# A change to a kernel

A Trainium2 kernel in raw Bass. Each change is traced through the code before it is run; then its result is given, and at the end why.

## The inputs

The reference program's inputs, by name, type and shape:

~~~text
x: float32 [32, 32, 256]
itok_B_1_198: int32 [32]
itok_B_0_7: int32 [32]
L0_cond_weights: float32 [200, 32, 32]
L0_ffn_ln1_w: float32 [256]
L0_ffn_ln2_w: float32 [256]
L0_ffn_wq: float32 [256, 2048]
L0_ffn_wk: float32 [256, 512]
L0_ffn_wv: float32 [256, 512]
L0_ffn_wo: float32 [2048, 256]
L0_ffn_gate_w: float32 [32, 256]
L0_ffn_bias_e: float32 [32]
L0_ffn_weg: float32 [32, 256, 128]
L0_ffn_weu: float32 [32, 256, 128]
L0_ffn_wed: float32 [32, 128, 256]
L0_ffn_wsg: float32 [256, 128]
L0_ffn_wsu: float32 [256, 128]
L0_ffn_wsd: float32 [128, 256]
L1_cond_weights: float32 [8, 32, 32]
L1_ffn_U: float32 [8, 256, 64]
L1_ffn_V: float32 [8, 64, 256]
L1_ffn_W1: float32 [256, 256]
L1_ffn_b1: float32 [256]
L1_ffn_W2: float32 [256, 8]
L1_ffn_b2: float32 [8]
~~~

## The kernel

This version passes the check below. Parts that the changes do not touch are left out, as marked.

~~~python
import numpy as np
import concourse.bass as bass
from concourse import mybir
from contextlib import ExitStack
B, S, H = 32, 32, 256
TOK = B * S
P = 128
NT = TOK // P
BT = P // S
HC = H // P
HQ, HKV, D = 16, 4, 128
GQ = HQ // HKV
NPAIR = HKV // 2
FR = D // 2
NC = 2
CT = NT // NC
CW = TOK // NC
E, K, I = 32, 4, 128
NSUB = 8
R = 64
KR = NSUB * R
MOE_TILES = TOK * K // P + E
EPS = 1e-6
NORM_MIN = 1e-12
THETA = 10000.0
SM_SCALE = float(1.0 / np.sqrt(np.float32(D)))
MASKED = float(-1e9 * np.sqrt(D))
RSQRT_SEED = 1597463007.0
C_IDENT = 0
C_COS = C_IDENT + P
C_SIN = C_COS + S
C_MASK = C_SIN + 2 * S
C_TRI = C_MASK + S
C_IOTA = C_TRI + P
C_ROW0 = C_IOTA + E
C_PART = C_ROW0 + E
C_PMOD = C_PART + 1
C_TOK = C_PMOD + 1
C_END = C_TOK + NT
# ... lines 40 to 56 left out
def build(nc, x, cond0, cond1, w_cond0, w_cond1, consts, ln1, ln2, wq, wk, wv, wo, gate, bias_e,
          weg, weu, wed, wsg, wsu, wsd, u_t, v_t, w1, b1, w2, b2, out):
    F32, BF16, I32, U32 = mybir.dt.float32, mybir.dt.bfloat16, mybir.dt.int32, mybir.dt.uint32
    ALU, ACT, AX = mybir.AluOpType, mybir.ActivationFunctionType, mybir.AxisListType.X
    ctx = ExitStack()
    with ctx:
        def sb(name, shape, dt=F32):
            return ctx.enter_context(nc.sbuf_tensor(name, shape, dt))
        def sem(name):
            return ctx.enter_context(nc.semaphore(name))
# ... lines 67 to 90 left out
        ones = sb("ones", [P, P], BF16)
        rank = sb("rank", [P, NT, E])
        row_of = sb("row_of", [P, NT, E])
        row_f = sb("row_f", [P, NT, K])
        row_i = sb("row_i", [P, NT, K], I32)
        slot_i = sb("slot_i", [P, NT, K], I32)
        tab = sb("tab", [P, 6, E])
        tab_i = sb("tab_i", [P, 2, E], I32)
        col = sb("col", [P, 8])
        src_i = sb("src_i", [P, MOE_TILES], I32)
        tok_i = sb("tok_i", [P, NT], I32)
        zeros_i = sb("zeros_i", [P, P], I32)
        block_i = sb("block_i", [P, 1], I32)
        tile_tok_i = sb("tile_tok_i", [P, P], I32)
        expert_of = sb("expert_of", [1, MOE_TILES], I32)
        wsg_sb = sb("wsg_sb", [P, HC, I])
        wsu_sb = sb("wsu_sb", [P, HC, I])
        wsd_sb = sb("wsd_sb", [P, H])
        sh = sb("sh", [P, CW])
        sizes = dict(wq=HC * NPAIR * GQ * 2 * P, wk=HC * NPAIR * 2 * P, wv=HC * HKV * D, rope=2 * 2 * 2 * CW,
                     q=2 * 2 * CW * GQ, k=2 * 2 * CW * 2, v=CT * HKV * D, pr=2 * 512, prT=2 * 512, wo=HQ * H, oT=HQ * CW)
        arena = sb("arena", [P, sum(sizes.values())])
        starts, at = {}, 0
        for name, size in sizes.items():
            starts[name] = at
            at += size
        def part(name):
            return arena[:, starts[name]:starts[name] + sizes[name]]
        wq_sb = part("wq").rearrange("p (c g j e n) -> p c g j e n", c=HC, g=NPAIR, j=GQ, e=2)
        wk_sb = part("wk").rearrange("p (c g e n) -> p c g e n", c=HC, g=NPAIR, e=2)
        wv_sb = part("wv").rearrange("p (c n) -> p c n", c=HC)
        wo_sb = part("wo").rearrange("p (h n) -> p h n", h=HQ)
        rope_cs = part("rope").rearrange("p (w n e t) -> p w n e t", w=2, n=2, e=2)
        rope_c, rope_s = rope_cs[:, 0], rope_cs[:, 1]
        q_sb = part("q").rearrange("p (u e b j s) -> p u e b j s", u=2, e=2, b=CT * BT, j=GQ)
        k_sb = part("k").rearrange("p (u e b g s) -> p u e b g s", u=2, e=2, b=CT * BT, g=2)
        v_sb = part("v").rearrange("p (i n) -> p i n", i=CT)
        pr = part("pr").rearrange("p (n i s b k) -> p n i s b k", n=2, i=2, s=2, b=BT)
        prT = part("prT").rearrange("p (n i s q) -> p n i s q", n=2, i=2, s=2)
        oT = part("oT").rearrange("p (h t) -> p h t", h=HQ)
        GU = E * HC * 2 * I
        wgu_sb = arena[:, 0:GU].rearrange("p (e c m n) -> p e c m n", e=E, c=HC, m=2)
        wed_sb = arena[:, GU:GU + E * H].rearrange("p (e n) -> p e n", e=E)
        GU_EARLY = starts["q"] // (HC * 2 * I)
        assert GU + E * H <= starts["pr"]
        st = sb("st", [P, 2, 3, CT * BT])
        XB = 4
        x_first = arena[:, starts["oT"]:starts["oT"] + NT * H].rearrange("p (i t) -> p i t", i=NT)
        mix = arena[0:B, starts["oT"] + NT * H:starts["oT"] + NT * H + 2 * S * S].rearrange("b (m n) -> b m n", m=2)
        free = [starts["pr"]]
        def late(n):
            free[0] += n
            assert free[0] <= at
            return arena[:, free[0] - n:free[0]]
        xg = late(XB * H).rearrange("p (n t) -> p n t", n=XB)
        xgT = late(2 * H).rearrange("p (n c t) -> p n c t", n=2, c=HC)
        th = late(2 * I).rearrange("p (n t) -> p n t", n=2)
        ga = late(2 * I).rearrange("p (n t) -> p n t", n=2)
        hm = late(2 * I).rearrange("p (n t) -> p n t", n=2)
        hmT = late(2 * P).rearrange("p (n t) -> p n t", n=2)
        ye = late(XB * H).rearrange("p (n t) -> p n t", n=XB)
        yg = late(2 * K * H).rearrange("p (n k t) -> p n k t", n=2, k=K)
        zT = late(2 * H).rearrange("p (n c t) -> p n c t", n=2, c=HC)
        hT = late(2 * H).rearrange("p (n c t) -> p n c t", n=2, c=HC)
        al = late(2 * 4 * NSUB).rearrange("p (n m t) -> p n m t", n=2, m=4)
        vx = late(2 * KR).rearrange("p (n t) -> p n t", n=2)
        vxT = late(2 * KR).rearrange("p (n m t) -> p n m t", n=2, m=KR // P)
        tile_tok = late(P)
        slot_f = late(NT * K).rearrange("p (i k) -> p i k", k=K)
        x_again = late(NT * H).rearrange("p (i t) -> p i t", i=NT)
        ut_sb = late(KR // P * H).rearrange("p (m n) -> p m n", n=H)
        vt_sb = late(HC * KR).rearrange("p (c n) -> p c n", c=HC)
        w1_sb = late(HC * H).rearrange("p (c n) -> p c n", c=HC)
        b1_sb = late(HC)
        w2_sb = late(HC * NSUB).rearrange("p (c n) -> p c n", c=HC)
        b2_sb = late(NSUB)
        mixd = nc.dram_tensor("mixing", (2, B, S * S), F32, kind="Internal").ap()
        xd = nc.dram_tensor("normed_tokens", (TOK, H), F32, kind="Internal").ap()
        token_map = nc.dram_tensor("token_map", (E * TOK, 1), I32, kind="Internal").ap()
        yd = nc.dram_tensor("expert_out", (MOE_TILES * P, H), F32, kind="Internal").ap()
        ps = ctx.enter_context(nc.psum_tensor("ps", [P, 8, 512], F32))
        ident = cst[:, C_IDENT:C_COS]
        cosT = cst[:, C_COS:C_SIN]
        sinT = cst[:, C_SIN:C_MASK].rearrange("p (e s) -> p e s", e=2)
        mask = cst[:, C_MASK:C_TRI]
        ld_subj = sem("ld_subj")
        ld_first = sem("ld_first")
        ld_x = sem("ld_x")
        ld_qkv = sem("ld_qkv")
        ld_wo = sem("ld_wo")
        mix_stored = [sem(f"mix_stored{m}") for m in range(2)]
        mix_gathered = [sem(f"mix_gathered{m}") for m in range(2)]
        wbd_zeroed = sem("wbd_zeroed")
        wbd_ready = [sem(f"wbd_ready{m}") for m in range(2)]
        ring_filled = sem("ring_filled")
        act_freed = sem("act_freed")
        dve_freed = sem("dve_freed")
        dve_step = sem("dve_step")
        k_zeroed = sem("k_zeroed")
        rope_prod = sem("rope_prod")
        rope_done = sem("rope_done")
        scores_filled = sem("scores_filled")
        scores_read = sem("scores_read")
        shifted = sem("shifted")
        exp_done = sem("exp_done")
        probs_ready = sem("probs_ready")
        probsT_filled = sem("probsT_filled")
        probsT_ready = sem("probsT_ready")
        pv_filled = sem("pv_filled")
        o_copied_act = sem("o_copied_act")
        o_copied_dve = sem("o_copied_dve")
        ld_router = sem("ld_router")
        ld_moe = sem("ld_moe")
        ld_again = sem("ld_again")
        ld_l1 = sem("ld_l1")
        x1s_ready = sem("x1s_ready")
        x2s_ready = sem("x2s_ready")
        squares_done = sem("squares_done")
        logits_shifted = sem("logits_shifted")
        logits_exp = sem("logits_exp")
        chosen_ready = sem("chosen_ready")
        tri_ready = sem("tri_ready")
        shared_tanh = sem("shared_tanh")
        shared_ready = sem("shared_ready")
        rows_ready = sem("rows_ready")
        scattered = sem("scattered")
        zeros_ready = sem("zeros_ready")
        map_cleared = sem("map_cleared")
        tok_ready = sem("tok_ready")
        xn_stored = sem("xn_stored")
        blocks_ready = sem("blocks_ready")
        map_gathered = sem("map_gathered")
        tile_tok_ready = sem("tile_tok_ready")
        tables_ready = sem("tables_ready")
        gathered = [sem(f"gathered{n}") for n in range(XB)]
        x_filled = sem("x_filled")
        x_copied = sem("x_copied")
        g_filled = sem("g_filled")
        tanh_done = sem("tanh_done")
        ga_made = sem("ga_made")
        h_made = sem("h_made")
        h_filled = sem("h_filled")
        h_copied = sem("h_copied")
        y_filled = sem("y_filled")
        y_copied = sem("y_copied")
        y_stored = [sem(f"y_stored{n}") for n in range(XB)]
        picked_up = [sem(f"picked_up{n}") for n in range(2)]
        combined = sem("combined")
        z_filled = sem("z_filled")
        z_copied = sem("z_copied")
        hid_filled = sem("hid_filled")
        hid_ready = sem("hid_ready")
        alpha_filled = sem("alpha_filled")
        alpha_shifted = sem("alpha_shifted")
        alpha_exp = sem("alpha_exp")
        vx_filled = sem("vx_filled")
        vx_ready = sem("vx_ready")
        vxT_filled = sem("vxT_filled")
        vxT_ready = sem("vxT_ready")
        o_filled = sem("o_filled")
        final_ready = sem("final_ready")
        stored = sem("stored")
        units = [(c, g) for c in range(NC) for g in range(NPAIR)]
        DVE_JOBS = ("cond", "k", "q", "wo", "logits", "shared_gu", "rank", "table", "shared_y")
        jobs = [("cond", 0), ("cond", 1), ("xT", 0)]
        def qk_jobs(c, g):
            return [("k", c, g)] + [("q", c, g, j) for j in range(GQ)]
        def v_jobs(c):
            return [("v", c, n) for n in range(CT // 2)]
        jobs += qk_jobs(0, 0) + [("xT", 1)] + v_jobs(0) + qk_jobs(0, 1) + qk_jobs(1, 0) + v_jobs(1)
        jobs += [("wo", 0)] + qk_jobs(1, 1) + [("x2T", 0), ("logits", 0), ("shared_gu", 0), ("rank", 0), ("shared_y", 0)]
        jobs += [("wo", 1), ("x2T", 1), ("logits", 1), ("shared_gu", 1), ("rank", 1), ("table", 0), ("shared_y", 1)]
        place = {job: n for n, job in enumerate(jobs)}
        freed_by = {}
        count = {"act": 0, "dve": 0}
        for job in jobs:
            who = "dve" if job[0] in DVE_JOBS else "act"
            count[who] += 1
            freed_by[job] = (dve_freed if who == "dve" else act_freed, count[who])
        def slot(job):
            n = place[job] % 2
            return ps[:, 2 * n:2 * n + 2, :]
        def wait_filled(eng, job):
            eng.wait_ge(ring_filled, place[job] + 1)
        ropes = [job for job in jobs if job[0] in ("k", "q")]
        rope_no = {job: n for n, job in enumerate(ropes)}
        def o_dst(g, n, b):
            heads = oT[:, 2 * g * GQ:2 * (g + 1) * GQ, :]
            return heads.rearrange("p j (n i b q) -> p n b i j q", n=2, b=BT, q=S)[:, n, b]
        def o_src(b):
            return ps[:, 4 + b, :].rearrange("p (i j q) -> p i j q", i=2, q=S)
        block = ctx.enter_context(nc.Block())
        @block.sync
        def _(sp):
            sp.dma_start(subj[:, 0:1], cond0).then_inc(ld_subj, 16)
            sp.dma_start(subj[:, 1:2], cond1).then_inc(ld_subj, 16)
            sp.dma_start(x_first, x.rearrange("(i b) c t -> (b c) i t", b=BT)).then_inc(ld_x, 16)
            sp.dma_start(cst[:], consts).then_inc(ld_first, 16)
            sp.dma_start(ln1_sb[:], ln1).then_inc(ld_first, 16)
            sp.dma_start(wk_sb[:], wk).then_inc(ld_qkv, 16)
            sp.dma_start(wq_sb[:], wq).then_inc(ld_qkv, 16)
            sp.dma_start(wv_sb[:], wv).then_inc(ld_qkv, 16)
            sp.dma_start(wo_sb[:], wo).then_inc(ld_wo, 16)
            for dst, src in ((gate_sb[:], gate), (bias_sb[:], bias_e.broadcast_to([P, E])),
                             (ln2_sb[:], ln2.broadcast_to([P, H])), (wsg_sb[:], wsg), (wsu_sb[:], wsu), (wsd_sb[:], wsd)):
                sp.dma_start(dst, src).then_inc(ld_router, 16)
            sp.wait_ge(zeros_ready, 1)
            sp.dma_start(token_map.rearrange("(p a n) o -> p a (n o)", p=P, n=P),
                         zeros_i[:, None, :].broadcast_to([P, E * TOK // P // P, P])).then_inc(map_cleared, 16)
            x_rows = xd.rearrange("(i p) t -> p i t", p=P)
            sp.wait_ge(x2s_ready, 1)
            sp.dma_start(x_rows[:, 0:CT, :], xs[:, 0:CT, :]).then_inc(xn_stored, 16)
            sp.wait_ge(rope_done, len(ropes))
            for e0, e1 in ((0, GU_EARLY), (GU_EARLY, E)):
                if e0:
                    sp.wait_ge(scores_filled, 2 * len(units))
                for m, w in enumerate((weg, weu)):
                    sp.dma_start(wgu_sb[:, e0:e1, :, m, :], w[:, e0:e1]).then_inc(ld_moe, 16)
            sp.wait_ge(pv_filled, 2 * len(units))
            sp.dma_start(wed_sb, wed).then_inc(ld_moe, 16)
            sp.wait_ge(x2s_ready, 2)
            sp.dma_start(x_rows[:, CT:NT, :], xs[:, CT:NT, :]).then_inc(xn_stored, 16)
            sp.wait_ge(*freed_by["wo", 1])
            sp.dma_start(x_again, x.rearrange("(i b) c t -> (b c) i t", b=BT)).then_inc(ld_again, 16)
            for dst, src in ((ut_sb, u_t), (vt_sb, v_t), (w1_sb, w1), (b1_sb, b1), (w2_sb, w2),
                             (b2_sb, b2.broadcast_to([P, NSUB]))):
                sp.dma_start(dst, src).then_inc(ld_l1, 16)
            def store_y(n, k):
                sp.wait_ge(y_copied, n + 1)
                sp.dma_start(yd[bass.ds(n * P, P), :], ye[:, k, :]).then_inc(y_stored[k], 16)
            with sp.Fori(0, MOE_TILES // XB) as g:
                for k in range(XB):
                    store_y(g * XB + k, k)
            o_t = out.rearrange("(i b) c t -> i (b c) t", b=BT)
            for i in range(NT):
                sp.wait_ge(final_ready, i + 1)
                sp.dma_start(o_t[i], h_sb[:, i, :]).then_inc(stored, 16)
            sp.wait_ge(stored, 16 * NT)
        @block.gpsimd
        def _(pool):
            pool.wait_ge(ld_subj, 32)
            for m, w in enumerate((w_cond0, w_cond1)):
                pool.indirect_dma_start(out=mix[:, m, :], out_offset=None, in_=w,
                                        in_offset=bass.IndirectOffsetOnAxis(ap=subj[:, m:m + 1], axis=0)
                                        ).then_inc(mix_gathered[m], 16)
            pool.wait_ge(k_zeroed, 1)
            for n, job in enumerate(ropes):
                kind, c, g = job[:3]
                u = units.index((c, g))
                pool.wait_ge(rope_prod, n + 1)
                if u >= 2:
                    pool.wait_ge(scores_filled, 2 * (u - 1))
                a = rope_c[:, n % 2].rearrange("p e (b s) -> p e b s", s=S)
                b = rope_s[:, n % 2].rearrange("p e (b s) -> p e b s", s=S)
                if kind == "k":
                    for s in range(2):
                        lanes = slice(FR * s, FR * s + FR)
                        last = nc.gpsimd.tensor_tensor(k_sb[lanes, u % 2, :, :, s, :], a[lanes], b[lanes], ALU.add)
                else:
                    last = nc.gpsimd.tensor_tensor(q_sb[:, u % 2, :, :, job[3], :], a, b, ALU.add)
                last.then_inc(rope_done, 1)
                if kind == "k":
                    pool.wait_ge(rope_done, n + 1)
            pool.wait_ge(map_cleared, 16)
            pool.wait_ge(tok_ready, 1)
            for c in range(NC):
                pool.wait_ge(rows_ready, c + 1)
                for i in range(c * CT, (c + 1) * CT):
                    for k in range(K):
                        pool.indirect_dma_start(out=token_map, out_offset=bass.IndirectOffsetOnAxis(ap=row_i[:, i, k:k + 1], axis=0),
                                                in_=tok_i[:, i:i + 1], in_offset=None).then_inc(scattered, 16)
            pool.wait_ge(blocks_ready, 1)
            pool.wait_ge(scattered, 16 * NT * K)
            pool.indirect_dma_start(out=tile_tok_i[0:MOE_TILES, :], out_offset=None,
                                    in_=token_map.rearrange("(a n) o -> a (n o)", n=P),
                                    in_offset=bass.IndirectOffsetOnAxis(ap=block_i[0:MOE_TILES, :], axis=0)).then_inc(map_gathered, 16)
            pool.wait_ge(tables_ready, 1)
            pool.wait_ge(xn_stored, 32)
            for n in range(MOE_TILES):
                if n >= XB:
                    pool.wait_ge(x_filled, n - XB + 1)
                pool.indirect_dma_start(out=xg[:, n % XB, :], out_offset=None, in_=xd,
                                        in_offset=bass.IndirectOffsetOnAxis(ap=src_i[:, n:n + 1], axis=0)
                                        ).then_inc(gathered[n % XB], 16)
            for k in range(XB):
                pool.wait_ge(y_stored[k], 16 * (MOE_TILES // XB))
            for i in range(NT):
                if i >= 2:
                    pool.wait_ge(combined, i - 1)
                for k in range(K):
                    pool.indirect_dma_start(out=yg[:, i % 2, k, :], out_offset=None, in_=yd,
                                            in_offset=bass.IndirectOffsetOnAxis(ap=slot_i[:, i, k:k + 1], axis=0)
                                            ).then_inc(picked_up[i % 2], 16)
        @block.scalar
        def _(act):
            act.wait_ge(wbd_zeroed, 1)
            for m in range(2):
                act.wait_ge(mix_gathered[m], 16)
                act.dma_start(mixd[m], mix[:, m, :]).then_inc(mix_stored[m], 16)
                act.wait_ge(mix_stored[m], 16)
                rows = mixd[m].rearrange("(i q) (c d) -> q c i d", q=BT, c=S)
                for q in range(BT):
                    act.dma_start(wbd[S * q:S * q + S, m, :, S * q:S * q + S], rows[q]).then_inc(wbd_ready[m], 16)
            for c in range(NC):
                act.wait_ge(*freed_by["cond", c])
                for i in range(CT):
                    last = nc.scalar.activation(xs[:, c * CT + i, :], h_sb[:, c * CT + i, :], ACT.Square,
                                                accum_out=ss[:, c * CT + i:c * CT + i + 1])
                last.then_inc(squares_done, 1)
            def copy_xT(c):
                wait_filled(act, ("xT", c))
                if c == 0:
                    act.wait_ge(ld_first, 32)
                for hc in range(HC):
                    last = nc.scalar.activation(xT[:, hc, c * CW:(c + 1) * CW], slot(("xT", c))[:, hc, :], ACT.Copy,
                                                scale=ln1_sb[:, hc:hc + 1])
                last.then_inc(act_freed, 1)
            def copy_v(c):
                for n in range(CT // 2):
                    wait_filled(act, ("v", c, n))
                    nc.scalar.activation(v_sb[:, 2 * n:2 * n + 2, :], slot(("v", c, n)), ACT.Copy).then_inc(act_freed, 1)
            def exps(u):
                for s in range(2):
                    act.wait_ge(shifted, 2 * u + s + 1)
                    nc.scalar.activation(pr[:, s], pr[:, s], ACT.Exp, scale=SM_SCALE).then_inc(exp_done, 1)
            def copy_probsT(u):
                for s in range(2):
                    act.wait_ge(probsT_filled, 2 * u + s + 1)
                    nc.scalar.activation(prT[:, s], ps[:, 6 + s, :].rearrange("p (i k t) -> p i k t", i=2, k=2),
                                         ACT.Copy).then_inc(probsT_ready, 1)
            def copy_o(u):
                c, g = units[u]
                for n in range(2):
                    act.wait_ge(pv_filled, 2 * u + n + 1)
                    for b in range(2):
                        last = nc.scalar.activation(o_dst(g, n, b), o_src(b), ACT.Copy)
                    last.then_inc(o_copied_act, 1)
            copy_xT(0)
            copy_xT(1)
            copy_v(0)
            exps(0)
            copy_probsT(0)
            copy_o(0)
            exps(1)
            copy_probsT(1)
            copy_o(1)
            copy_v(1)
            exps(2)
            def squares(c):
                act.wait_ge(dve_freed, freed_by["wo", c][1])
                for i in range(c * CT, (c + 1) * CT):
                    last = nc.scalar.activation(xs[:, i, :], h_sb[:, i, :], ACT.Square, accum_out=ss[:, i:i + 1])
                last.then_inc(squares_done, 1)
            def router(c):
                wait_filled(act, ("x2T", c))
                nc.scalar.activation(xT[:, :, c * CW:(c + 1) * CW], slot(("x2T", c)), ACT.Copy).then_inc(act_freed, 1)
                act.wait_ge(logits_shifted, c + 1)
                p = probs[:, c * CT:(c + 1) * CT, :]
                nc.scalar.activation(p, p, ACT.Exp).then_inc(logits_exp, 1)
                wait_filled(act, ("shared_gu", c))
                if c:
                    act.wait_ge(ring_filled, place["shared_y", c - 1] + 1)
                nc.scalar.activation(sh[:], slot(("shared_gu", c))[:, 0, :], ACT.Tanh, scale=0.5).then_inc(shared_tanh, 1)
            squares(0)
            copy_probsT(2)
            copy_o(2)
            exps(3)
            router(0)
            copy_probsT(3)
            copy_o(3)
            squares(1)
            router(1)
            def copy_x(n, k, first):
                act.wait_ge(x_filled, n + 1)
                if not first:
                    act.wait_ge(g_filled, n - 1)
                nc.scalar.activation(xgT[:, k % 2], ps[:, k % 2, 0:H].rearrange("p (c t) -> p c t", c=HC),
                                     ACT.Copy).then_inc(x_copied, 1)
            def tanh(n, k, first):
                act.wait_ge(g_filled, n + 1)
                if not first:
                    act.wait_ge(h_made, n - 1)
                nc.scalar.activation(th[:, k % 2], ps[:, 2 + k % 2, 0:I], ACT.Tanh, scale=0.5).then_inc(tanh_done, 1)
            def copy_y(n, k, first):
                act.wait_ge(y_filled, n + 1)
                if not first:
                    act.wait_ge(y_stored[k], (n - k) * (16 // XB))
                nc.scalar.activation(ye[:, k, :], ps[:, 6 + k % 2, 0:H], ACT.Copy).then_inc(y_copied, 1)
            copy_x(0, 0, True)
            copy_x(1, 1, True)
            tanh(0, 0, True)
            copy_x(2, 2, False)
            tanh(1, 1, True)
            copy_x(3, 3, False)
            tanh(2, 2, False)
            copy_y(0, 0, True)
            for k in range(XB - 1):
                copy_x(XB + k, k, False)
                tanh(XB + k - 1, (k - 1) % XB, False)
                copy_y(k + 1, k + 1, True)
            with act.Fori(1, MOE_TILES // XB - 1) as g:
                for k in range(XB):
                    n = g * XB + XB - 1 + k
                    copy_x(n, (k - 1) % XB, False)
                    tanh(n - 1, (k - 2) % XB, False)
                    copy_y(n - 3, k, False)
            n = MOE_TILES - 1
            copy_x(n, 3, False)
            tanh(n - 1, 2, False)
            copy_y(n - 3, 0, False)
            tanh(n, 3, False)
            copy_y(n - 2, 1, False)
            copy_y(n - 1, 2, False)
            copy_y(n, 3, False)
            act.wait_ge(ld_l1, 16 * 6)
            for i in range(NT):
                act.wait_ge(z_filled, i + 1)
                nc.scalar.activation(zT[:, i % 2], ps[:, 0, 0:H].rearrange("p (c t) -> p c t", c=HC), ACT.Copy).then_inc(z_copied, 1)
                if i:
                    act.wait_ge(vxT_filled, i)
                    nc.scalar.activation(vxT[:, (i - 1) % 2], ps[:, 5, :].rearrange("p (m t) -> p m t", t=P),
                                         ACT.Copy).then_inc(vxT_ready, 1)
                act.wait_ge(hid_filled, i + 1)
                for hc in range(HC):
                    last = nc.scalar.activation(hT[:, i % 2, hc], ps[:, 1, hc * P:(hc + 1) * P], ACT.Relu, bias=b1_sb[:, hc:hc + 1])
                last.then_inc(hid_ready, 1)
                act.wait_ge(alpha_shifted, i + 1)
                nc.scalar.activation(al[:, i % 2, 1], al[:, i % 2, 0], ACT.Exp, accum_out=al[:, i % 2, 3, 1:2]).then_inc(alpha_exp, 1)
            act.wait_ge(vxT_filled, NT)
            nc.scalar.activation(vxT[:, (NT - 1) % 2], ps[:, 5, :].rearrange("p (m t) -> p m t", t=P), ACT.Copy).then_inc(vxT_ready, 1)
        @block.vector
        def _(dve):
            step = [0]
            def link(ins):
                step[0] += 1
                ins.then_inc(dve_step, 1)
                dve.wait_ge(dve_step, step[0])
            def rsqrt_mean(c, v, y, t):
                link(nc.vector.tensor_scalar(v, ss[:, c * CT:(c + 1) * CT], 1.0 / H, EPS, ALU.mult, ALU.add))
                link(nc.vector.tensor_scalar(y.bitcast(I32), v.bitcast(I32), -0.5, RSQRT_SEED, ALU.mult, ALU.add))
                for _ in range(3):
                    link(nc.vector.scalar_tensor_tensor(out=t, in0=y, scalar=-0.5, in1=y, op0=ALU.mult, op1=ALU.mult))
                    link(nc.vector.tensor_tensor(t, t, v, ALU.mult))
                    link(nc.vector.scalar_tensor_tensor(out=y, in0=t, scalar=1.5, in1=y, op0=ALU.add, op1=ALU.mult))
            nc.vector.memset(wbd[:], 0.0).then_inc(wbd_zeroed, 1)
            nc.vector.memset(k_sb[:], 0.0).then_inc(k_zeroed, 1)
            for c in range(NC):
                wait_filled(dve, ("cond", c))
                nc.vector.tensor_copy(h_sb[:, c * CT:(c + 1) * CT, :], slot(("cond", c)).rearrange("p b (i t) -> p (b i) t", t=H)
                                      ).then_inc(dve_freed, 1)
                v, y, t = rs[:, 0], rs[:, 1], rs[:, 2]
                dve.wait_ge(squares_done, c + 1)
                rsqrt_mean(c, v, y, t)
                for i in range(CT):
                    n = c * CT + i
                    last = nc.vector.tensor_scalar(xs[:, n, :], h_sb[:, n, :], y[:, i:i + 1], None, ALU.mult)
                last.then_inc(x1s_ready, 1)
            def rope(job):
                n = rope_no[job]
                wait_filled(dve, job)
                if n >= 2:
                    dve.wait_ge(rope_done, n - 1)
                y = slot(job).rearrange("p e (b s) -> p e b s", s=S)
                shape = [P, 2, CW // S, S]
                nc.vector.tensor_tensor(rope_c[:, n % 2].rearrange("p e (b s) -> p e b s", s=S), y,
                                        cosT[:, None, None, :].broadcast_to(shape), ALU.mult)
                ins = nc.vector.tensor_tensor(rope_s[:, n % 2].rearrange("p e (b s) -> p e b s", s=S), y[:, ::-1],
                                              sinT[:, :, None, :].broadcast_to(shape), ALU.mult)
                ins.then_inc(dve_freed, 1)
                dve.wait_ge(dve_freed, freed_by[job][1])
                dve.sem_inc(rope_prod, 1)
            def rows_of(n):
                return pr[:, n].rearrange("p i s b k -> p (i s b) k")
            def softmax_shift(u):
                for n in range(2):
                    dve.wait_ge(scores_filled, 2 * u + n + 1)
                    link(nc.vector.tensor_tensor(rows_of(n), ps[:, 4 + n, :].rearrange("p (n t) -> p n t", t=S),
                                                 mask[:, None, :].broadcast_to([P, CT * BT, S]), ALU.add))
                    link(nc.vector.tensor_reduce(st[:, n, 0], rows_of(n), AX, ALU.max))
                    nc.vector.tensor_tensor(rows_of(n), rows_of(n), st[:, n, 0, :, None].broadcast_to([P, CT * BT, S]),
                                            ALU.subtract).then_inc(shifted, 1)
            def softmax_norm(u):
                for n in range(2):
                    dve.wait_ge(exp_done, 2 * u + n + 1)
                    link(nc.vector.tensor_reduce(st[:, n, 1], rows_of(n), AX, ALU.add))
                    link(nc.vector.reciprocal(st[:, n, 2], st[:, n, 1]))
                    nc.vector.tensor_tensor(rows_of(n), rows_of(n), st[:, n, 2, :, None].broadcast_to([P, CT * BT, S]),
                                            ALU.mult).then_inc(probs_ready, 1)
            def copy_o(u):
                c, g = units[u]
                for n in range(2):
                    dve.wait_ge(pv_filled, 2 * u + n + 1)
                    for b in range(2, BT):
                        last = nc.vector.tensor_copy(o_dst(g, n, b), o_src(b))
                    last.then_inc(o_copied_dve, 1)
            def residual(c):
                wait_filled(dve, ("wo", c))
                hc = h_sb[:, c * CT:(c + 1) * CT, :]
                y = slot(("wo", c)).rearrange("p b (i t) -> p (b i) t", t=H)
                nc.vector.tensor_tensor(hc, y, hc, ALU.add).then_inc(dve_freed, 1)
            def second_norm(c):
                dve.wait_ge(squares_done, NC + c + 1)
                if c == 0:
                    dve.wait_ge(ld_router, 16 * 6)
                v, y, t = rs[:, 0], rs[:, 1], rs[:, 2]
                rsqrt_mean(c, v, y, t)
                for i in range(CT):
                    n = c * CT + i
                    last = nc.vector.scalar_tensor_tensor(out=xs[:, n, :], in0=h_sb[:, n, :], scalar=y[:, i:i + 1],
                                                          in1=ln2_sb[:], op0=ALU.mult, op1=ALU.mult)
                last.then_inc(x2s_ready, 1)
            def router_shift(c):
                wait_filled(dve, ("logits", c))
                y = slot(("logits", c))[:, 0, 0:CT * E].rearrange("p (i e) -> p i e", e=E)
                link(nc.vector.tensor_reduce(rt[:, 0], y, AX, ALU.max))
                ins = nc.vector.tensor_tensor(probs[:, c * CT:(c + 1) * CT, :], y,
                                              rt[:, 0, :, None].broadcast_to([P, CT, E]), ALU.subtract)
                ins.then_inc(dve_freed, 1)
                dve.wait_ge(dve_freed, freed_by["logits", c][1])
                dve.sem_inc(logits_shifted, 1)
            def router_choose(c):
                tiles = slice(c * CT, (c + 1) * CT)
                p = probs[:, tiles, :]
                dve.wait_ge(logits_exp, c + 1)
                link(nc.vector.tensor_reduce(rt[:, 1], p, AX, ALU.add))
                link(nc.vector.reciprocal(rt[:, 2], rt[:, 1]))
                link(nc.vector.tensor_tensor(p, p, rt[:, 2, :, None].broadcast_to([P, CT, E]), ALU.mult))
                link(nc.vector.tensor_tensor(biased[:, tiles, :], p, bias_sb[:, None, :].broadcast_to([P, CT, E]), ALU.add))
                for i in range(c * CT, (c + 1) * CT):
                    last = nc.vector.max(top[:, i, :], biased[:, i, :])
                link(last)
                for i in range(c * CT, (c + 1) * CT):
                    last = nc.vector.max_index(top_at[:, i, :], top[:, i, :], biased[:, i, :])
                link(last)
                link(nc.vector.tensor_copy(top_f[:, tiles, :], top_at[:, tiles, 0:K]))
                flags = picked[:, tiles].rearrange("p i k e -> p (i k) e")
                link(nc.vector.tensor_tensor(flags, cst[:, None, C_IOTA:C_ROW0].broadcast_to([P, CT * K, E]),
                                             top_f[:, tiles, :].rearrange("p i k -> p (i k)")[:, :, None].broadcast_to([P, CT * K, E]),
                                             ALU.is_equal))
                with nc.allow_low_precision(reason="sums of flags are 0 or 1"):
# ... lines 631 to 640 left out
            def shared_hidden(c):
                dve.wait_ge(shared_tanh, c + 1)
                y = slot(("shared_gu", c))
                link(nc.vector.scalar_tensor_tensor(out=sh[:], in0=sh[:], scalar=1.0, in1=y[:, 0, :], op0=ALU.add, op1=ALU.mult))
                nc.vector.scalar_tensor_tensor(out=sh[:], in0=sh[:], scalar=0.5, in1=y[:, 1, :],
                                               op0=ALU.mult, op1=ALU.mult).then_inc(dve_freed, 1)
            def rows(c):
                tiles = slice(c * CT, (c + 1) * CT)
                wait_filled(dve, ("rank", c))
                y = slot(("rank", c))[:, 0, 0:CT * E].rearrange("p (i e) -> p i e", e=E)
                link(nc.vector.tensor_copy(rank[:, tiles, :], y))
                link(nc.vector.tensor_tensor(row_of[:, tiles, :], rank[:, tiles, :],
                                             cst[:, None, C_ROW0:C_PART].broadcast_to([P, CT, E]), ALU.add))
                link(nc.vector.tensor_tensor(tmp_ke[:], picked[:, tiles], row_of[:, tiles, None, :].broadcast_to([P, CT, K, E]), ALU.mult))
                link(nc.vector.tensor_reduce(row_f[:, tiles, :], tmp_ke[:], AX, ALU.add))
                nc.vector.tensor_copy(row_i[:, tiles, :], row_f[:, tiles, :]).then_inc(rows_ready, 1)
                if c == 0:
                    dve.sem_inc(dve_freed, 1)
            def tile_tables():
# ... lines 660 to 685 left out
                M = MOE_TILES
# ... lines 687 to 694 left out
            def shared_add(c):
                wait_filled(dve, ("shared_y", c))
                hc = h_sb[:, c * CT:(c + 1) * CT, :]
                ins = nc.vector.tensor_tensor(hc, slot(("shared_y", c)).rearrange("p b (i t) -> p (b i) t", t=H), hc, ALU.add)
                ins.then_inc(dve_freed, 1)
# ... lines 700 to 746 left out
            def hidden(n, k, first):
                dve.wait_ge(tanh_done, n + 1)
                g, u = ps[:, 2 + k % 2, 0:I], ps[:, 2 + k % 2, I:2 * I]
                nc.vector.scalar_tensor_tensor(out=ga[:, k % 2], in0=th[:, k % 2], scalar=1.0, in1=g,
                                               op0=ALU.add, op1=ALU.mult).then_inc(ga_made, 1)
                dve.wait_ge(ga_made, n + 1)
                if not first:
                    dve.wait_ge(h_filled, n - 1)
                nc.vector.tensor_tensor(hm[:, k % 2], ga[:, k % 2], u, ALU.mult).then_inc(h_made, 1)
            def copy_h(n, k, first):
                dve.wait_ge(h_filled, n + 1)
                if not first:
                    dve.wait_ge(y_filled, n - 1)
                nc.vector.tensor_copy(hmT[:, k % 2], ps[:, 4 + k % 2, 0:P]).then_inc(h_copied, 1)
# ... lines 761 to 776 left out
            def combine(i):
                dve.wait_ge(picked_up[i % 2], 16 * K * (i // 2 + 1))
                for k in range(K):
                    ins = nc.vector.scalar_tensor_tensor(out=h_sb[:, i, :], in0=yg[:, i % 2, k, :], scalar=w4[:, i, k:k + 1],
                                                         in1=h_sb[:, i, :], op0=ALU.mult, op1=ALU.add)
                    if k < K - 1:
                        link(ins)
                ins.then_inc(combined, 1)
            def finish(i):
                dve.wait_ge(o_filled, i + 1)
                nc.vector.tensor_tensor(h_sb[:, i, :], ps[:, 6 + i % 2, 0:H], h_sb[:, i, :], ALU.add).then_inc(final_ready, 1)
# ... lines 788 to 809 left out
        def _(pe):
            def claim(job):
                n = place[job]
                if n >= 2:
                    pe.wait_ge(*freed_by[jobs[n - 2]])
            pe.wait_ge(wbd_ready[0], 16 * BT)
            pe.wait_ge(ld_x, 16)
            for c in range(NC):
# ... lines 818 to 822 left out
            def transpose_first(c):
                claim(("xT", c))
                if c == 0:
                    pe.wait_ge(ld_first, 32)
                pe.wait_ge(x1s_ready, c + 1)
                for i in range(CT):
                    for hc in range(HC):
                        last = nc.tensor.transpose(slot(("xT", c))[:, hc, i * P:(i + 1) * P],
                                                   xs[:, c * CT + i, hc * P:(hc + 1) * P], ident)
                last.then_inc(ring_filled, 1)
# ... lines 833 to 847 left out
            def project_v(c):
                for job in v_jobs(c):
                    claim(job)
                    for n in range(2):
                        i = c * CT + 2 * job[2] + n
                        for hc in range(HC):
                            last = nc.tensor.matmul(slot(job)[:, n, :], xT[:, hc, i * P:(i + 1) * P], wv_sb[:, hc, :],
                                                    start=(hc == 0), stop=(hc == HC - 1))
                    last.then_inc(ring_filled, 1)
            def scores(u):
# ... lines 858 to 860 left out
                for n in range(2):
                    bank = ps[:, 4 + n, :].rearrange("p (i s b k) -> p i b s k", i=2, s=2, b=BT)
                    for i in range(2):
                        for b in range(BT):
                            blk = (2 * n + i) * BT + b
                            for e in range(2):
                                last = nc.tensor.matmul(bank[:, i, b], q_sb[:, u % 2, e, blk].rearrange("p j q -> p (j q)"),
# ... lines 868 to 870 left out
            def transpose_probs(u):
                for n in range(2):
                    pe.wait_ge(probs_ready, 2 * u + n + 1)
                    if u and n == 0:
                        pe.wait_ge(o_copied_dve, 2 * u)
                    for i in range(2):
                        for s in range(2):
                            last = nc.tensor.transpose(ps[:, 6 + n, (2 * i + s) * P:(2 * i + s + 1) * P],
                                                       pr[:, n, i, s].rearrange("p b k -> p (b k)"), ident)
                    last.then_inc(probsT_filled, 1)
            def attend(u, n):
# ... lines 882 to 888 left out
                for i in range(2):
                    for s in range(2):
                        kv = 2 * g + s
                        for b in range(BT):
                            rows = slice(S * b, S * b + S)
                            last = nc.tensor.matmul(ps[:, 4 + b, (2 * i + s) * P:(2 * i + s + 1) * P],
# ... lines 895 to 897 left out
            def project_o(c):
                claim(("wo", c))
                pe.wait_ge(o_copied_act, 4 * (c + 1))
                pe.wait_ge(o_copied_dve, 4 * (c + 1))
                if c == 0:
                    pe.wait_ge(ld_wo, 16)
                y = slot(("wo", c)).rearrange("p b (i t) -> p (b i) t", t=H)
                for i in range(CT):
                    for h in range(HQ):
                        last = nc.tensor.matmul(y[:, i, :], oT[:, h, i * P:(i + 1) * P], wo_sb[:, h, :],
                                                start=(h == 0), stop=(h == HQ - 1))
                last.then_inc(ring_filled, 1)
            def transpose_second(c):
                claim(("x2T", c))
                pe.wait_ge(x2s_ready, c + 1)
                for i in range(CT):
                    for hc in range(HC):
                        last = nc.tensor.transpose(slot(("x2T", c))[:, hc, i * P:(i + 1) * P],
                                                   xs[:, c * CT + i, hc * P:(hc + 1) * P], ident)
                last.then_inc(ring_filled, 1)
# ... lines 918 to 950 left out
            def shared_out(c):
                claim(("shared_y", c))
                pe.wait_ge(*freed_by["shared_gu", c])
                y = slot(("shared_y", c)).rearrange("p b (i t) -> p (b i) t", t=H)
                for i in range(CT):
                    last = nc.tensor.matmul(y[:, i, :], sh[:, i * P:(i + 1) * P], wsd_sb[:], start=True, stop=True)
                last.then_inc(ring_filled, 1)
# ... lines 958 to 984 left out
            M = MOE_TILES
# ... lines 986 to 991 left out
            def transpose_x(n, k, first):
                pe.wait_ge(gathered[k], (n - k) * (16 // XB) + 16)
                if not first:
                    pe.wait_ge(x_copied, n - 1)
                for hc in range(HC):
                    last = nc.tensor.transpose(ps[:, k % 2, hc * P:(hc + 1) * P], xg[:, k, hc * P:(hc + 1) * P], ident)
                last.then_inc(x_filled, 1)
            expert_reg = [pe.alloc_register(name=f"expert_{k}") for k in range(XB)]
            def load_expert(n, k):
                pe.reg_load(expert_reg[k], expert_of[0:1, bass.ds(n, 1)])
            def expert(k):
                return bass.ds(pe.snap(expert_reg[k], min_val=0, max_val=E - 1), 1)
            def gate_up(n, k, first):
                pe.wait_ge(x_copied, n + 1)
                if not first:
                    pe.wait_ge(h_made, n - 1)
                e = expert(k)
                for hc in range(HC):
                    w = wgu_sb[:, e, hc].rearrange("p e m n -> p (e m n)")
                    last = nc.tensor.matmul(ps[:, 2 + k % 2, 0:2 * I], xgT[:, k % 2, hc, :], w, start=(hc == 0), stop=(hc == HC - 1))
                last.then_inc(g_filled, 1)
            def transpose_h(n, k, first):
                pe.wait_ge(h_made, n + 1)
                if not first:
                    pe.wait_ge(h_copied, n - 1)
                nc.tensor.transpose(ps[:, 4 + k % 2, 0:P], hm[:, k % 2], ident).then_inc(h_filled, 1)
            def down(n, k, first):
                pe.wait_ge(h_copied, n + 1)
                if not first:
                    pe.wait_ge(y_copied, n - 1)
                w = wed_sb[:, expert(k), :].rearrange("p e n -> p (e n)")
                nc.tensor.matmul(ps[:, 6 + k % 2, 0:H], hmT[:, k % 2], w, start=True, stop=True).then_inc(y_filled, 1)
# ... lines 1024 to 1063 left out
            pe.wait_ge(ld_l1, 16 * 6)
            pe.wait_ge(wbd_ready[1], 16 * BT)
            pe.wait_ge(y_copied, MOE_TILES)
            def transpose_vx(i):
                pe.wait_ge(vx_ready, i + 1)
                for m in range(KR // P):
                    last = nc.tensor.transpose(ps[:, 5, m * P:(m + 1) * P], vx[:, i % 2, m * P:(m + 1) * P], ident)
                last.then_inc(vxT_filled, 1)
            def low_rank_out(i):
                pe.wait_ge(vxT_ready, i + 1)
                if i >= 2:
                    pe.wait_ge(final_ready, i - 1)
                for m in range(KR // P):
                    last = nc.tensor.matmul(ps[:, 6 + i % 2, 0:H], vxT[:, i % 2, m, :], ut_sb[:, m, :],
                                            start=(m == 0), stop=(m == KR // P - 1))
                last.then_inc(o_filled, 1)
# ... lines 1080 to 1115 left out
    def g(name):
        return np.asarray(a[name])
    def feat(w, n):
        return w.reshape(HC, P, n).transpose(1, 0, 2)
# ... lines 1120 to 1139 left out
def kernel(**inputs):
    import concourse.bacc as bacc
    from concourse.bass_utils import run_bass_kernel_spmd
    arrays = {name: np.ascontiguousarray(v) for name, v in layout(inputs).items()}
    nc = bacc.Bacc("TRN2", target_bir_lowering=False, num_devices=1)
    args = {name: nc.dram_tensor(name, v.shape, mybir.dt.from_np(v.dtype), kind="ExternalInput").ap()
            for name, v in arrays.items()}
    args["out"] = nc.dram_tensor("out", (B, S, H), mybir.dt.float32, kind="ExternalOutput").ap()
    build(nc, **args)
    r = run_bass_kernel_spmd(nc, [arrays], core_ids=[0])
    return r.results[0]["out"]
~~~

## The check

Each version is built for the chip and then run in the instruction-level simulator with its race detector on. The run must end, and the outputs must be finite and agree with the reference within bounds. A version can fail by a data race, a semaphore race, a deadlock, NaN or inf, wrong values, a read of memory that it has not written, or a refusal by the build. The simulator fills memory that was never written with NaN and refuses most reads of bytes that still belong to an earlier tile.

## Change 1, to the kernel above

~~~diff
--- before.py
+++ after.py
@@ -288,6 +288,7 @@
             sp.dma_start(cst[:], consts).then_inc(ld_first, 16)
             sp.dma_start(ln1_sb[:], ln1).then_inc(ld_first, 16)
             sp.dma_start(wk_sb[:], wk).then_inc(ld_qkv, 16)
+            sp.wait_ge(wbd_ready[0], 16 * BT)
             sp.dma_start(wq_sb[:], wq).then_inc(ld_qkv, 16)
             sp.dma_start(wv_sb[:], wv).then_inc(ld_qkv, 16)
             sp.dma_start(wo_sb[:], wo).then_inc(ld_wo, 16)
@@ -383,14 +384,15 @@
                                             ).then_inc(picked_up[i % 2], 16)
         @block.scalar
         def _(act):
-            act.wait_ge(wbd_zeroed, 1)
-            for m in range(2):
+            def mixing_matrices(m):
                 act.wait_ge(mix_gathered[m], 16)
                 act.dma_start(mixd[m], mix[:, m, :]).then_inc(mix_stored[m], 16)
                 act.wait_ge(mix_stored[m], 16)
                 rows = mixd[m].rearrange("(i q) (c d) -> q c i d", q=BT, c=S)
                 for q in range(BT):
                     act.dma_start(wbd[S * q:S * q + S, m, :, S * q:S * q + S], rows[q]).then_inc(wbd_ready[m], 16)
+            act.wait_ge(wbd_zeroed, 1)
+            mixing_matrices(0)
             for c in range(NC):
                 act.wait_ge(*freed_by["cond", c])
                 for i in range(CT):
@@ -427,6 +429,7 @@
                     last.then_inc(o_copied_act, 1)
             copy_xT(0)
             copy_xT(1)
+            mixing_matrices(1)
             copy_v(0)
             exps(0)
             copy_probsT(0)
~~~

### Trace

1. Hunks in order.
   - Hunk 1, sync: `sp.wait_ge(wbd_ready[0], 16 * BT)` is added between the `wk` and `wq` loads. It touches the issue time of the later SP loads and semaphore `wbd_ready[0]` (BT = 4, so value 64).
   - Hunk 2, scalar: the `for m in range(2)` loop becomes `mixing_matrices(m)`, and only m = 0 is called at the start. It touches `mix`, `mixd`, `wbd`, `mix_gathered`, `mix_stored` and `wbd_ready`.
   - Hunk 3, scalar: `mixing_matrices(1)` is called after `copy_xT(1)` and before `copy_v(0)`.

2. Can the SP wait close a cycle? `wbd_ready[0]` gets 4 increments of 16 from ACT. ACT needs `wbd_zeroed` and `mix_gathered[0]`. The first comes from the DVE `memset(wbd[:], 0.0)`, which has no wait before it. The second comes from Pool after `pool.wait_ge(ld_subj, 32)`, and both `subj` loads are issued by SP ahead of the new wait. The loads of `x_first`, `cst`, `ln1_sb` and `wk` also come earlier. Nothing upstream of the 64 needs `wq` or any later SP item, so SP proceeds.

3. Is 64 an ambiguous value? With four DMAs in flight on one semaphore, an intermediate value would say little, as the Trainium skill's DMA page warns. Here 64 is the sum of all four (q = 0..3) and nothing else increments `wbd_ready[0]`, so only full completion meets it. PE's wait for the same value is unaffected. For `ld_qkv`, the three increments of 16 remain; the consumer's wait is in a left-out part of PE's stream, and only the issue time moves.

4. Can ACT block for ever at `mixing_matrices(1)`? It waits for `mix_gathered[1]` at 16; Pool issues both gathers before `pool.wait_ge(k_zeroed, 1)`, so Pool needs nothing from ACT first. It then waits for its own DMA on `mix_stored[1]`. Before it stand `copy_xT(0)` and `copy_xT(1)`, whose job sources are cond, x1s and the qk jobs of unit (0,0). Those need the `wk` and `wq` loads, which step 2 shows arriving. None of them names `wbd_ready[1]`; its only printed wait is PE's late `pe.wait_ge(wbd_ready[1], 16 * BT)`, before the low-rank layer.

5. The delayed read of `mix[:, 1, :]` is the real question, because `mix` aliases `oT`. `x_first` takes NT*H = 2048 floats from `starts["oT"]`. `mix` takes the next 2*1024, at offsets 2048 to 4096, partitions 0 to 31; m = 1 sits at 3072 to 4096. `oT` has rows of CW = 512 per head, so m = 1 covers heads 6 and 7. `copy_o(0)` has g = 0 and writes heads 0 to 7, which hits those bytes. Could that write come before the DMA has read them?

6. ACT's own write: `copy_o(0)` follows `mixing_matrices(1)` in the stream, after `act.wait_ge(mix_stored[m], 16)`. The full increment means the data has landed in `mixd`, so the source has been read. DVE's write: `copy_o(0)` waits `pv_filled` >= 1, which PE raises after `attend(0, 0)`. Attend's waits are left out in part; its operands include `prT` and `v_sb`, which ACT writes in `copy_probsT(0)` and `copy_v(0)`. Both stand after the new call, and `probsT_ready` is the semaphore for the first. That chain runs mix_stored, ACT, PE, DVE, so the overwrite is ordered after the read.

7. Other aliasing writers in that interval: `late` regions start at `starts["pr"]`, and the only one over the m = 1 bytes is `x_again`, whose load follows `freed_by["wo", 1]`. `pr`, `prT` and `wo` lie below `oT`. No other writer falls between the gather and the store.

8. The `wbd` and `mixd` side: the m = 1 DMAs write `wbd[..., 1, ...]` while PE may read m = 0, which is a disjoint index. The zero fill is ordered because ACT waits `wbd_zeroed` before either call. Reading `mixd[1]` follows the wait on its store, which the DMA page demands, since sharing a queue does not order a read after a write. The `wbd[..., 1, ...]` consumer waits for 64, all four loads.

9. ACT neighbours: `copy_xT(1)` writes `xT` and `copy_v(0)` writes `v_sb`; the new DMAs touch neither. The count in `act_freed` is unchanged, since the function increments only its own semaphores.

10. Weighing: no fault was followed to a failure. The riskiest access is the late store from `mix[:, 1, :]` under `oT`; it is closed by `act.wait_ge(mix_stored[m], 16)` ahead of `copy_v(0)` and `copy_probsT(0)`, on which every `copy_o(0)` depends. The forecast is a pass, with the left-out waits of attend as the residual doubt.

Verdict before the run: it passes the check (chance of passing: 92 in 100).

### Result

The version failed with a data race.

~~~text
RaceCondition: Serialization hazard (Pool instruction with Q7 core 4 reading SBUF partitions 64-79 then Pool instruction with Q7 core 0 reading SBUF partitions 64-79): the earlier instruction completes at semaphore $108 >= 16 and engine Pool has only waited for $108 >= 0 when the current instruction issues; two Q7 cores both reading, or both writing, the same 16 SBUF partitions at the same time can corrupt data and hang the Pool engine (seen on trn2 hardware). Make the Pool engine wait for the earlier instruction's completion before it issues the current one.
Earlier instruction:
I-164 :  PL DMACopy out=[dt.float32@arena_set+33792:[[38912, 32], [1, 1024]]] in=[dt.float32@w_cond1_set:[[1024, 8], [1, 1024]], dt.int32@subj_set+1:[[2, 32], [1, 1]], R[Pool_last_index_162]] queue=qPoolDynamic mode=Copy oob_is_err=True cce_op=AluOpType.bypass single_packet=False ant_dge_precooked=False  update:S[mix_gathered1]+=16
Current instruction:
I-168 :  PL TensorTensor out=[dt.float32@arena_set+2508832:[[38912, 64], [64, 32], [1, 32]]] in=[dt.float32@arena_set+2496512:[[38912, 64], [1, 1024]], dt.float32@arena_set+2498560:[[38912, 64], [1, 1024]]] op=AluOpType.add  update:S[rope_done]++1
~~~

## Trying a fix

No step of the trace compares Pool's gathers with its rope adds. I-164 is the m = 1 gather: its output starts at column 33792 = 30720 (`starts["oT"]`) + 3072, and it raises `mix_gathered1`. I-168 is the first "k" add with s = 1: 2508832 = 64 * 38912 + 18464, and 18464 is the start of `k_sb` plus 32. Its `lanes` start at partition 64, so core 0 reads partitions 64-79, which core 4 may still read for the gather. Before the change, ACT waited for both `mix_gathered` semaphores ahead of `copy_xT(0)`, which feeds the k projection, DVE's rope and `rope_prod`. Moving `mixing_matrices(1)` behind `copy_xT(1)` removed the m = 1 link. Pool itself must wait for `mix_gathered[1]` before the rope loop, which leaves ACT's new order intact. Gather 0 keeps its chain through `mixing_matrices(0)`.

~~~diff
--- before.py
+++ after.py
@@ -335,4 +335,5 @@
                                         in_offset=bass.IndirectOffsetOnAxis(ap=subj[:, m:m + 1], axis=0)
                                         ).then_inc(mix_gathered[m], 16)
+            pool.wait_ge(mix_gathered[1], 16)
             pool.wait_ge(k_zeroed, 1)
             for n, job in enumerate(ropes):
~~~

Only the m = 1 gather raises `mix_gathered[1]`, by 16, so the wait covers its full completion before any rope add issues. The gather needs only `ld_subj` at 32, from SP loads ahead of SP's new wait, so no cycle arises, and no count changes. Gather 0 stays ordered through `wbd_ready[0]`, PE and `rope_prod`. The residual risk is another order that ACT's early m = 1 work supplied to a left-out line; the known buffers show none. Chance of passing: 93 in 100.

The patched version passed the check.

The run confirms that the Pool-side wait for the m = 1 gather closes the reported race and that no second fault follows; the patched version was not run on a chip. The patch cures the fault and leaves ACT's and SP's new order alone. It gives up a possible overlap of that gather with the first rope add of s = 0, whose lanes start at partition 0. That the k projection waits for `copy_xT(0)`, on which the account of the old order rests, stands in left-out lines of PE; the message and the two passing versions agree with it.

## Why change 1 failed

The rule on two Q7 cores over the same 16 partitions comes from the message; the Trainium skill's GPSIMD page adds that consecutive Pool instructions are no barrier between cores, so the issue order on Pool protected nothing here. Before the change, only ACT's early wait, passed on through other engines to `rope_prod`, did. The hazard is real on trn2, though overlap there would depend on timing (not run).

The trace in hindsight. What step 9 says of ACT holds, but "ACT neighbours: ..." examines only ACT, and no step asks which other engine relied on the moved `act.wait_ge(mix_gathered[m], 16)`. Step 4 notes that "Pool issues both gathers before `pool.wait_ge(k_zeroed, 1)`" and uses this only against deadlock. It does not ask what Pool issues next.

The printed code shows it: the adds with `lanes = slice(FR * s, FR * s + FR)` follow, and at n = 0 they wait only for `k_zeroed` and `rope_prod`. The job `("k", 0, 0)` stands before `("xT", 1)` in `jobs`, so the first `rope_prod` no longer depends on any wait for the second gather. The wait added in the patched version supplies that order.

The arithmetic of step 5 recounts correctly. Step 6 rests in part on left-out waits and operands of `attend`, and the pass of the patched version bears out its conclusion. Step 10 ranks the `oT` alias as riskiest and so passes over the Q7 pair; its forecast of a pass was wrong.

To carry over. When a wait on the semaphore of a Pool gather or compute instruction moves later on another engine or goes away, trace whether Pool's next compute instructions were ordered after that instruction only through it, above all those with operands that start at a partition other than 0.
